# A change to a kernel

A Trainium2 kernel in raw Bass for eight cores. Each change is traced through the code before it is run; then its result is given, and at the end why.

## The inputs

The reference program's inputs, by name, type and shape, before any split over the cores:

~~~text
x: float32 [4, 64, 64, 128]
L0_conv_kernel_f: float32 [1, 1, 128, 16]
L0_conv_kernel_g: float32 [1, 1, 128, 16]
L0_conv_kernel_h: float32 [1, 1, 128, 128]
L0_conv_gamma: float32 [1]
L1_conv_gamma: float32 [1]
L2_conv_ln1_g: float32 [128]
L2_conv_ln1_b: float32 [128]
L2_conv_qkv_w: float32 [128, 384]
L2_conv_qkv_b: float32 [384]
L2_conv_rpb: float32 [4, 13, 13]
L2_conv_proj_w: float32 [128, 128]
L2_conv_proj_b: float32 [128]
L2_conv_ln2_g: float32 [128]
L2_conv_ln2_b: float32 [128]
L2_conv_fc1_w: float32 [128, 512]
L2_conv_fc1_b: float32 [512]
L2_conv_fc2_w: float32 [512, 128]
L2_conv_fc2_b: float32 [128]
L3_conv_W1: float32 [3, 3, 128, 128]
L3_conv_b1: float32 [128]
L3_conv_W2: float32 [3, 3, 128, 256]
L3_conv_b2: float32 [256]
L3_conv_Wq: float32 [128, 4]
L3_conv_bq: float32 [4]
L3_conv_Wk: float32 [128, 4]
L3_conv_bk: float32 [4]
L3_conv_Wv: float32 [128, 16]
L3_conv_bv: float32 [16]
L3_conv_W3: float32 [128, 128]
L3_conv_b3: float32 [128]
~~~

## The kernel

This version passes the check below. Parts that the changes do not touch are left out, as marked.

~~~python
from contextlib import ExitStack
import numpy as np
import concourse.bass as bass
import concourse.mybir as mybir
F32 = mybir.dt.float32
F32R = mybir.dt.float32r
BF16 = mybir.dt.bfloat16
ACT = mybir.ActivationFunctionType
ALU = mybir.AluOpType
AX = mybir.AxisListType
P = 128
BATCH = 4
CORES = 8
HW = 64
C = 128
N = HW * HW
TILES = N // P
CHUNK = 512
CHUNKS = N // CHUNK
# ... lines 20 to 24 left out
    def ps(self, name, shape, dt=F32):
# ... lines 26 to 50 left out
def column_softmax_attention(nc, x, x_tok, w_fg, w_h, masks, gamma, early):
    RING = 6
# ... lines 53 to 57 left out
    QUARTER = 1024
# ... lines 59 to 61 left out
    with ExitStack() as ctx:
# ... lines 63 to 81 left out
        score_ps = [mem.ps(f"score{i}", [P, QUARTER]) for i in range(2)]
# ... lines 83 to 90 left out
        rounded_ready, stacked = mem.sem("rounded_ready"), mem.sem("stacked")
# ... lines 92 to 96 left out
        exp_ready = mem.sem("exp_ready")
# ... lines 98 to 108 left out
        def _(sp):
# ... lines 110 to 120 left out
            sp.wait_ge(stacked, 2)
            early.load(sp)
        @block.tensor
        def _(pe):
            pe.wait_ge(ident_in, 16)
            def scores(t):
                for q in range(QUARTERS):
                    i = t * QUARTERS + q
                    pe.wait_ge(score_copied, i + 1)
                    for half in range(QUARTER // CHUNK):
                        a, rows = q * QUARTER + half * CHUNK, slice(HALF * half, HALF * half + HALF)
                        mm = pe.matmul(score_ps[i % 2][:, half * CHUNK:(half + 1) * CHUNK],
# ... lines 133 to 135 left out
            def values(pair):
                pe.wait_ge(exp_ready, GROUP * (pair + 1))
# ... lines 138 to 147 left out
            def turn(g):
                pe.wait_ge(x_in[[start <= g < end for start, end in LOADS].index(True)], 32)
# ... lines 150 to 154 left out
            def turn_out(g):
                pe.wait_ge(value_added, (PAIRS - 1) * CHUNKS + g + 5)
                pe.wait_ge(out_step, g + 1)
                for k in range(4):
                    t = 4 * g + k
                    mm = pe.transpose(score_ps[g % 2][:, k * P:(k + 1) * P], value[:, t * P:(t + 1) * P], ident[:, :])
# ... lines 161 to 165 left out
            for g in range(CHUNKS):
                pe.wait_ge(x_copied, g + 1)
                if g >= 2:
                    pe.wait_ge(stacked, 2 * (g - 1))
                for n in range(2):
                    mm = pe.matmul(score_ps[g % 2][:, n * CHUNK:(n + 1) * CHUNK], fg_w[:, n, :], x_ch[:, g * CHUNK:(g + 1) * CHUNK],
# ... lines 172 to 183 left out
            pe.wait_ge(stacked, 2 * CHUNKS)
            for t in range(LEAD_TILES):
                for q, _ in enumerate(scores(t)):
# ... lines 187 to 189 left out
            for pair in range(PAIRS):
                ahead = range(GROUP * pair + LEAD_TILES, min(GROUP * (pair + 1) + LEAD_TILES, TILES))
                steps = (step for t in ahead for step in scores(t))
                for c, _ in enumerate(values(pair)):
# ... lines 194 to 203 left out
        def _(act):
# ... lines 205 to 207 left out
            def round_parts(g):
                act.wait_ge(fg_made, g + 1)
                if g >= DEPTH:
                    act.wait_ge(stacked, 2 * (g - DEPTH + 1))
                act.activation(rounded[:, g % DEPTH, :, :].rearrange("p n c -> p (n c)"), score_ps[g % 2][:, :], ACT.Copy).then_inc(rounded_ready, 1)
# ... lines 213 to 220 left out
            for t in range(TILES):
# ... lines 222 to 226 left out
                act.activation(exps[:, slot, :], exps[:, slot, :], ACT.Exp, bias=neg_max[:, slot:slot + 1],
                               accum_out=total[:, slot:slot + 1]).then_inc(exp_ready, 1)
        @block.vector
        def _(dve):
# ... lines 231 to 235 left out
            def take_quarter(t, q):
                i, slot = t * QUARTERS + q, t % RING
                dve.wait_ge(scored, i + 1)
                dve.tensor_scalar(exps[:, slot, q * QUARTER:(q + 1) * QUARTER], score_ps[i % 2][:, :], 1.0, None,
# ... lines 240 to 244 left out
            def scale_h(t):
                slot = t % RING
                dve.wait_ge(exp_ready, t + 1)
# ... lines 248 to 260 left out
            def stack(g):
                dve.wait_ge(rounded_ready, g + 1)
                dve.sem_inc(waited, 1)
                for n, out in enumerate((f_stack, g_stack)):
                    dve.scalar_tensor_tensor(out[:, g * CHUNK:(g + 1) * CHUNK], rounded[:, g % DEPTH, n, :].bitcast(F32), mask[:, n:n + 1],
                                             score_ps[g % 2][:, n * CHUNK:(n + 1) * CHUNK], ALU.mult, ALU.add).then_inc(stacked, 1)
            for g in range(CHUNKS):
                stack(g)
            def add_residual(g):
                dve.wait_ge(out_turned, g + 1)
                dve.scalar_tensor_tensor(out_tok[:, 4 * g:4 * g + 4, :].rearrange("p t c -> p (t c)"),
                                         score_ps[g % 2][:, 0:CHUNK], gamma_col[:, 0:1],
# ... lines 273 to 293 left out
def cosine_attention(nc, y, y_stored, q_tokens, out_tokens, early, bias, bias_table, bias_in, dense, dense_cleared):
# ... lines 295 to 300 left out
    RING = 5
    PLAIN = 3
    LEAD = 4
    STEPS = IQ * JT
    BANKS = 4
    with ExitStack() as ctx:
# ... lines 307 to 338 left out
        energy_made, exp_ready = mem.sem("energy_made"), mem.sem("exp_ready")
# ... lines 340 to 352 left out
        def exps(i):
            return kept_tile(*divmod(i, JT)) if is_kept(i) else plain[:, PLAIN_STEPS.index(i) % PLAIN, :]
        def split_before(i):
            n = 0 if is_kept(i) else PLAIN_STEPS.index(i)
# ... lines 357 to 364 left out
        works = first_works + [("scale", c) for c in range(IQ)]
        DIAG = 2
        HAT = 3
# ... lines 368 to 382 left out
        def _(pe):
            early.wait(pe)
            pe.wait_ge(ones_ready, 1)
            def energy(i):
# ... lines 387 to 389 left out
                pe.wait_ge(exp_ready, i + 1)
# ... lines 391 to 414 left out
            def begin(work):
                w = works.index(work)
# ... lines 417 to 428 left out
            def scale(c):
                ps = begin(("scale", c))
# ... lines 431 to 437 left out
            for i in range(LEAD):
                energy(i)
            for i in range(STEPS):
                if i + LEAD < STEPS:
                    energy(i + LEAD)
                if i == STEPS - 1:
                    scale(0)
                    scale(1)
                value(i)
            for c in range(2, IQ):
                scale(c)
        @block.scalar
        def _(act):
            act.sem_inc(exp_ready, BANKS)
# ... lines 452 to 454 left out
            def square_tokens(w):
                n = works.index(("turn", w))
# ... lines 457 to 464 left out
            def keep_spread(c):
                n = works.index(("spread", c))
# ... lines 467 to 481 left out
            act.activation(warm[:, :], ones[:, 0:1], ACT.Exp)
            for i in range(STEPS):
# ... lines 484 to 486 left out
                act.activation(exps(i), energy_ps[i % BANKS][:, :], ACT.Exp if direct(i) else ACT.Copy,
                               accum_out=sums[:, jt, iq:iq + 1]).then_inc(exp_ready, 1)
            act.wait_ge(value_step, STEPS + RING)
            for k in range(KT):
                act.activation(out_cols[:, k, (IQ - 1) * CHUNK:], value_ps[k][:, :], ACT.Copy, scale=gamma_col[:, 0:1]).then_inc(value_taken, 1)
        @block.vector
        def _(dve):
# ... lines 494 to 509 left out
            def unit_columns(c):
                cols, first = slice(c * CHUNK, (c + 1) * CHUNK), HAT * c
                dve.wait_ge(length_ready, c + 1)
                if c > 0:
                    dve.wait_ge(hat_step, first)
                dve.tensor_tensor(hat[:, :, :], q_cols[:, :, cols], length[:, c:c + 1, :].to_broadcast([P, KT, CHUNK]),
                                  ALU.mult).then_inc(hat_step, 1)
                dve.wait_ge(hat_step, first + 1)
                dve.tensor_copy(hat_high[:, :, cols], hat[:, :, :]).then_inc(hat_step, 1)
                dve.wait_ge(hat_step, first + 2)
                dve.tensor_tensor(hat_low[:, :, cols], hat[:, :, :], hat_high[:, :, cols].bitcast(F32), ALU.subtract).then_inc(hat_step, 1)
            def token_low(w):
                n, tiles = works.index(("turn", w)), slice(2 * w, 2 * w + 2)
# ... lines 523 to 538 left out
            for i in range(STEPS):
# ... lines 540 to 542 left out
                dve.wait_ge(exp_ready, i + BANKS + 1)
# ... lines 544 to 553 left out
            def finish(c):
                w = works.index(("scale", c))
# ... lines 556 to 571 left out
SIDE = 8
# ... lines 573 to 589 left out
def pieces(u):
    runs = [(0, EDGE), (EDGE, SIDE - EDGE)] if u == 0 else [(0, SIDE - EDGE), (SIDE - EDGE, EDGE)] if u == BLOCKS - 1 else [(0, SIDE)]
    out = []
    for i, n in runs:
        x = SIDE * u + i
        out.append((i, n, window_start(x), window_start(x + 1) - window_start(x) if x + 1 < HW else 0, class_of(x), class_of(x + 1) - class_of(x)))
    return out
def grid(first, *dims):
    return bass.AP(first.tensor, first.offset, [list(first.ap[0])] + [list(d) for d in dims])
def neighbourhood_attention(nc, x, x_stored, x_tok, res, res_mean_var, v_dram, early, bias, bias_in, dense, dense_cleared):
    RING = 4
# ... lines 601 to 606 left out
    with ExitStack() as ctx:
# ... lines 608 to 631 left out
        maxima = mem.sb("maxima", [P, RING, SIDE])
        sums = mem.sb("sums", [P, RING, SIDE])
        inverse = mem.sb("inverse", [P, RING, SIDE])
        score_ps = [mem.ps(f"score{i}", [P, CHUNK]) for i in range(2)]
# ... lines 636 to 649 left out
        less_ready, exp_ready, sum_ready, inverse_ready = mem.sem("less_ready"), mem.sem("exp_ready"), mem.sem("sum_ready"), mem.sem("inverse_ready")
# ... lines 651 to 662 left out
        pre_uses.append(("keys", 7))
# ... lines 664 to 698 left out
        def _(pool):
# ... lines 700 to 704 left out
            for g in range(1, CHUNKS):
                if g in CLEAR_LATE:
                    pool.memset(dense_of(CLEAR_LATE[g]), 0.0).then_inc(dense_cleared, 1)
                pool.wait_ge(pre_copied, pre_uses.index(("turn", g)) + 1)
# ... lines 709 to 714 left out
            def subtract_maxima(k):
                s = k % RING
                pool.wait_ge(max_ready, k + 1)
                pool.tensor_tensor(logits[:, s, :, :], logits[:, s, :, :], maxima[:, s, :, None].to_broadcast([P, SIDE, KEYS]),
                                   ALU.subtract).then_inc(less_ready, 1)
            def weight(k):
                s, u = k % RING, k % BLOCKS
                pool.wait_ge(inverse_ready, k + 1)
                if k >= BLOCKS:
                    for made in turn_made:
                        pool.wait_ge(made, bank_uses.index(("unit", k - BLOCKS)) + 1)
# ... lines 726 to 738 left out
        def _(pe):
            early.wait(pe)
            for w, (use, g) in enumerate(pre_uses):
                ps = turn_ps[w % 4]
                if w >= 4:
                    pe.wait_ge(pre_copied, w - 3)
                    before, h = pre_uses[w - 4]
                    if before == "keys":
                        pe.wait_ge(k_split, h + 1)
                if use == "turn":
# ... lines 749 to 752 left out
                else:
                    pe.wait_ge(pre_copied, pre_uses.index(("turn", g)) + 1)
# ... lines 755 to 764 left out
            pe.matmul(score_ps[0][:, 0:HW], qkv_w[:, 0:C], x_sum[:, :], start=True, stop=True).then_inc(q_made, 1)
            pe.wait_ge(v_copied, CHUNKS)
            pe.wait_ge(k_split, CHUNKS)
            def scores(group, half):
# ... lines 769 to 772 left out
                for m in range(PER_GROUP):
                    b = PER_GROUP * group + m
                    y0 = region_start(b)
                    for step, (q, k) in enumerate(PARTS):
                        mm = pe.matmul(score_ps[half][:, 0:SPAN * REACH], q_diag[:, q, b * P:(b + 1) * P], k_img[k][:, x0:x0 + SPAN, y0:y0 + REACH],
                                       start=(m == 0 and step == 0), stop=(m == PER_GROUP - 1 and step == len(PARTS) - 1))
                mm.then_inc(scored, 1)
            def bank_free(use, j):
                n = bank_uses.index(use)
# ... lines 782 to 791 left out
            def values(k):
# ... lines 793 to 795 left out
                for used in turn_used:
                    pe.wait_ge(used, bank_uses.index(("unit", k)) + 1)
# ... lines 798 to 828 left out
        def _(act):
# ... lines 830 to 835 left out
            def normalise(k):
                act.wait_ge(shift_ready, k)
                for t in range(*GROUPS[k]):
                    act.activation(n_tok[:, t, :], x_tok[:, t, :], ACT.Identity, scale=std[:, t:t + 1], bias=shift[:, t:t + 1]).then_inc(x_normed, 1)
            act.activation(warm[:, :], eps[:, :], ACT.Sqrt)
            deviations(0)
            for w, (use, g) in enumerate(pre_uses):
                cols = slice(g * CHUNK, (g + 1) * CHUNK)
                act.wait_ge(pre_made, w + 1)
                if use == "turn":
                    act.activation(x_ch[:, cols], turn_ps[w % 4][:, :], ACT.Identity, scale=col[:, 0:1], bias=col[:, 1:2]).then_inc(pre_copied, 1)
# ... lines 847 to 851 left out
            act.activation(warm[:, :], eps[:, :], ACT.Exp)
            for stored in v_stored:
                act.wait_ge(stored, 16)
            def take_turned(k):
                n = bank_uses.index(("unit", k)) + 1
# ... lines 857 to 868 left out
            for i in range(UNITS + 3):
                if 2 <= i < UNITS + 2:
                    take_turned(i - 2)
                if i < UNITS:
                    s = i % RING
                    act.wait_ge(less_ready, i + 1)
                    act.activation(logits[:, s, :, :], logits[:, s, :, :], ACT.Exp).then_inc(exp_ready, 1)
# ... lines 876 to 882 left out
        def _(dve):
            early.wait(dve)
            for k, (start, end) in enumerate(GROUPS):
# ... lines 886 to 901 left out
            def split_keys(g):
                cols, w = slice(g * CHUNK, (g + 1) * CHUNK), pre_uses.index(("keys", g))
# ... lines 904 to 911 left out
            def make_queries():
                dve.wait_ge(small_ready, 2)
                dve.wait_ge(q_made, 1)
                dve.tensor_scalar(q_full[:, :], score_ps[0][:, 0:HW], SCALE, q_bias[:, 0:1], ALU.mult, ALU.add).then_inc(q_step, 1)
# ... lines 916 to 935 left out
            def add_bias(k):
# ... lines 937 to 943 left out
                for i, n, start, step, cls, cls_step in pieces(u):
                    at = (start - SPAN_START[half]) * REACH
                    dve.tensor_tensor(logits[:, s, i:i + n, :], grid(score_ps[half][:, at:at + 1], (REACH * step, n), (1, KEYS)),
                                      grid(bias[:, group, cls, 0:1], (KEYS * cls_step, n), (1, KEYS)), ALU.add).then_inc(biased, 1)
            def take_maxima(k):
                s = k % RING
                dve.wait_ge(biased, pieces_until(k))
                dve.tensor_reduce(maxima[:, s, :], logits[:, s, :, :], AX.X, ALU.max).then_inc(max_ready, 1)
            def invert_sums(k):
                s = k % RING
                dve.wait_ge(exp_ready, k + 1)
# ... lines 955 to 957 left out
            def take_turned(k):
                dve.wait_ge(turn_made[3], bank_uses.index(("unit", k)) + 1)
# ... lines 960 to 962 left out
            def add_projected(group):
                n = bank_uses.index(("project", group)) + 1
# ... lines 965 to 970 left out
            def res_stats(b):
                dve.wait_ge(turn_used[b % 4], bank_uses.index(("project", b // 4)) + 1)
# ... lines 973 to 998 left out
def mlp(nc, h_tok, mean_var, res, w_fc1, w_fc2, early, ahead):
    F = HID // P
    with ExitStack() as ctx:
# ... lines 1002 to 1079 left out
        def _(act):
# ... lines 1081 to 1087 left out
            def copy_turned(g):
# ... lines 1089 to 1091 left out
                act.activation(n_ch[:, g % 2, :], turn_ps[g % 2][:, :], ACT.Identity,
                               scale=col[:, 0:1], bias=col[:, 1:2]).then_inc(n_ready, 1)
# ... lines 1094 to 1146 left out
TAPS = 9
PW = HW + 2
PADS = 8
class GatedConstants:
# ... lines 1151 to 1162 left out
    def load(self, sp, w_stage):
        first = TAPS * C
        staged = {"w1": w_stage[:, 0:first].rearrange("p (t c) -> p t c", c=C), "w2": w_stage[:, first:].rearrange("p (t c) -> p t c", c=2 * C)}
        for n, source in self.sources.items():
            if n in staged:
                sp.dma_start(staged[n], source.rearrange("t p c -> p t c")).then_inc(self.const_in, 16)
            else:
                sp.dma_start(self.tile[n][:], source).then_inc(self.const_in, 16)
    def split_high(self, dve, w_stage):
        dve.wait_ge(self.const_in, 16 * self.CONSTS)
        dve.tensor_copy(self.w_high[:, :], w_stage[:, :]).then_inc(self.const_ready, 1)
        dve.tensor_copy(self.ident_bf[:, :], self.ident[:, :]).then_inc(self.const_ready, 1)
        dve.tensor_copy(self.tri_bf[:, :, :], self.tile["tri"][:, :, :]).then_inc(self.const_ready, 1)
    def split_low(self, dve, w_stage):
        dve.wait_ge(self.const_ready, 1)
        dve.tensor_tensor(self.w_low[:, :], w_stage[:, :], self.w_high[:, :].bitcast(F32), ALU.subtract).then_inc(self.const_ready, 1)
def gated_conv_attention(nc, x, work_tok, y, early, ahead):
    ROWS = CHUNK // HW
    PER = CHUNK // P
    DV = 16
    VE = DV + 1
    SCALE4 = 0.25
    OWN = TILES // 2
    OWN_CHUNKS = OWN // PER
    OWN_PER = PER // 2
    MX = CHUNKS + 1
    FLOOR = -1e10 / SCALE4
    RING = 6
    HALVES = 4
# ... lines 1192 to 1197 stand in the diff
        work = work_tok[:, :, :].rearrange("p t c -> p (t c)")
        c3_ring = work[:, 0:OWN * P]
        c3_own = work[:, OWN * P:N]
        qk = mem.sb("qk", [P, 2, CHUNK])
        part = mem.sb("part", [P, 2, CHUNK], BF16)
        q_stack = mem.sb("q_stack", [P, OWN * P], BF16)
        k_stack = mem.sb("k_stack", [P, N], BF16)
        v_row = mem.sb("v_row", [P, TILES * 2 * VE + P - 2 * VE])
        v_full = v_row[:, 0:TILES * 2 * VE].rearrange("p (t d) -> p t d", d=2 * VE)
        v_sum = v_full[:, :, 0:DV]
        v_ext = mem.sb("v_ext", [P, TILES, 2 * VE], F32R)
        exps = mem.sb("exps", [P, RING, CHUNK])
        exps_high = mem.sb("exps_high", [P, HALVES, CHUNK], F32R)
        exps_low = mem.sb("exps_low", [P, HALVES, CHUNK], F32R)
        low = exps[:, 0:3, :]
        gate = exps[:, 3:5, :]
        conv_out = gate
        sum_sb = mem.sb("sum_sb", [P, 2, CHUNK])
        x_pairs = x[:, :, :].rearrange("p (t s) c -> p s t c", s=2)
        out_tok = x_pairs[:, 0, :, :]
        maxima = mem.sb("maxima", [P, OWN, MX])
        neg_max = mem.sb("neg_max", [P, OWN])
        max_row = mem.sb("max_row", [OWN, 2, P])
        max_parts = mem.sb("max_parts", [OWN, 2, 3, P], BF16)
# ... lines 1222 to 1230 left out
        score_ps = [mem.ps(f"score{i}", [P, CHUNK]) for i in range(3)]
# ... lines 1232 to 1238 left out
        part_ready, rest_ready, stacked = mem.sem("part_ready"), mem.sem("rest_ready"), mem.sem("stacked")
        v_step, v_ready = mem.sem("v_step"), mem.sem("v_ready")
        first_made, first_used = mem.sem("first_made"), mem.sem("first_used")
        maxima_cleared, max_step = mem.sem("maxima_cleared"), mem.sem("max_step")
        max_stacked = [mem.sem(f"max_stacked{i}") for i in range(2)]
        score_made, exp_ready = mem.sem("score_made"), mem.sem("exp_ready")
        high_ready = {e: mem.sem(f"{e}_high_ready") for e in ("dve", "act")}
        low_ready_count = mem.sem("exps_low_ready")
        summed, sum_copied = mem.sem("summed"), mem.sem("sum_copied")
        w3_made, w3_ready = mem.sem("w3_made"), mem.sem("w3_ready")
        res_ready, inverse_step, out_step, out_ready = mem.sem("res_ready"), mem.sem("inverse_step"), mem.sem("out_step"), mem.sem("out_ready")
        waited = mem.waited()
        block = ctx.enter_context(nc.Block())
        y_v = y.rearrange("(t p) c -> p t c", p=P)
        KEYS_PER = 2 * PER
        SECOND = [(c, m) for c in range(OWN_CHUNKS) for m in range(KEYS_PER * (c + 1))]
        def masked_tile(c, m):
            return max(0, m - KEYS_PER * c) // 2
        starts = [SECOND.index((c, 0)) for c in range(1, OWN_CHUNKS)]
        TAKE_AT, MIX_AT, OUTPUT_AT = ([s + d for s in starts] for d in (5, 7, 13))
        def key_chunks(t):
            return (2 * t + 2 + PER - 1) // PER
        def first_width(t, c):
            return min(CHUNK, (2 * t + 2) * P - c * CHUNK)
# ... lines 1263 to 1270 stand in the diff
        def share(entries, k, n):
            return entries[len(entries) * k // n:len(entries) * (k + 1) // n]
        gate_first, value_first = [[] for _ in range(CHUNKS + 1)], [[] for _ in range(CHUNKS)]
        for g in range(CHUNKS - 1):
# ... lines 1275 to 1280 stand in the diff
            return c3_ring[:, g % PER * CHUNK:(g % PER + 1) * CHUNK]
        def project_uses(g):
            return [(name, g) for name in STACKS]
        begun = [("x", 0), ("x", 1), ("x", 2)]
        for g in range(CHUNKS):
            begun += [("conv1", g)] + ([("x", g + 3)] if g + 3 < CHUNKS else [])
        finished = list(begun)
        for g in range(CHUNKS):
            projected = project_uses(g - 1) if g > 0 else []
            values = [("v", g - 1)] if g > 0 else []
            begun += [("gate", g)] + projected + values + [("a", g)]
            finished += projected + [("gate", g)] + values + [("a", g)]
        rest = project_uses(CHUNKS - 1) + [("v", CHUNKS - 1)]
        for c in range(OWN_CHUNKS):
            rest += [("values", c), ("sums", c), ("skip", c)]
        begun += rest
        finished += rest
        owner = lambda use: "act" if use[0] in ("conv1", "gate", "q", "k") else "dve"
        copies = {e: [use for use in finished if owner(use) == e] for e in ("act", "dve")}
        def bank_of(use):
            return work_ps[begun.index(use) % 3]
        def made(eng, use):
            eng.wait_ge(work_made, finished.index(use) + 1)
        def copied(eng, use):
            e = owner(use)
            eng.wait_ge(act_copied if e == "act" else dve_copied, copies[e].index(use) + 2)
        SPLIT = [i for i, (c, m) in enumerate(SECOND) if m % 3 != 0]
        MADE_BY = {name: [i for i in SPLIT if SECOND[i][1] % 3 == kind] for name, kind in (("act", 1), ("dve", 2))}
        def split_step(i):
            return SECOND[i][1] % 3 != 0
        def high_name(i):
            return "act" if SECOND[i][1] % 3 == 1 else "dve"
        def high_made(eng, i):
            eng.wait_ge(high_ready[high_name(i)], MADE_BY[high_name(i)].index(i) + 1)
        def low_made(eng, i):
            eng.wait_ge(low_ready_count, SPLIT.index(i) + 1)
        def full_exps(i):
            c, m = SECOND[i]
            return exps[:, i % RING, masked_tile(c, m) * P:CHUNK]
        def half_of(ring, i):
            c, m = SECOND[i]
            return ring[:, SPLIT.index(i) % HALVES, masked_tile(c, m) * P:CHUNK]
        def high_half(eng, name, i):
            if not split_step(i) or high_name(i) != name:
                return
            eng.wait_ge(exp_ready, i + 4)
            if SPLIT.index(i) >= HALVES:
                eng.wait_ge(summed, SPLIT[SPLIT.index(i) - HALVES] + 1)
            high, full = half_of(exps_high, i), full_exps(i)
            copy = eng.tensor_copy(high, full) if name == "dve" else eng.activation(high, full, ACT.Copy)
            copy.then_inc(high_ready[name], 1)
        def low_half(dve, i):
# ... lines 1333 to 1335 left out
            dve.tensor_tensor(half_of(exps_low, i), full_exps(i), half_of(exps_high, i).bitcast(F32), ALU.subtract).then_inc(low_ready_count, 1)
        @block.sync
        def _(sp):
            for k, (first, end) in enumerate(GROUPS):
                sp.wait_ge(max_step, 6 * k + 6)
                for r in range(3):
                    sp.dma_start(q_stack[32 + r:33 + r, first * P:end * P], max_parts[0:end - first, k, r, :]).then_inc(max_stacked[k], 16)
# ... lines 1343 to 1366 left out
        def _(pe):
# ... lines 1368 to 1371 left out
            def begin(use):
                u = begun.index(use)
# ... lines 1374 to 1382 left out
                for t in range(TAPS):
                    dy, dx = divmod(t, 3)
                    w = slice(weight(t), weight(t) + C)
                    rows, cols = slice(ROWS * g + dy, ROWS * g + dy + ROWS), slice(dx, dx + HW)
                    mm = split_product(pe, ps[:, :], (w_high[:, w], w_low[:, w]), (high[:, rows, cols], low[:, rows, cols]),
                                       t == 0, t == TAPS - 1)
                    if t == TAPS - 1:
                        mm.then_inc(work_made, 1)
                    yield t
            def project(g):
                for name in STACKS:
                    ps = begin((name, g))
                    if name == "q":
                        pe.wait_ge(own_step, 2 * g + 2)
                        w, columns = w_q, c3_own[:, g * WIDTH["q"]:(g + 1) * WIDTH["q"]]
                    else:
                        copied(pe, ("a", g))
                        w, columns = w_k, c3(g)
                    pe.matmul(ps[:, 0:WIDTH[name]], w[:, :], columns, start=True, stop=True).then_inc(work_made, 1)
            def project_values(g):
                ps = begin(("v", g))
                copied(pe, ("a", g))
                for m in range(PER):
                    mm = pe.matmul(ps[:, m * P:(m + 1) * P], c3(g)[:, m * P:(m + 1) * P], w_v[:, :], start=True, stop=True)
# ... lines 1407 to 1414 stand in the diff
                    pe.transpose(ps[0:end - start, 0:P], neg_max[:, start:end], ident[:, :]).then_inc(first_made, 1)
                    return
                pe.wait_ge(stacked, t // OWN_PER + 1)
                wide = first_width(t, c)
                last = c == key_chunks(t) - 1
                mm = pe.matmul(ps[:, 0:wide], q_stack[:, t * P:(t + 1) * P], k_stack[:, c * CHUNK:c * CHUNK + wide],
                               start=True, stop=not last)
                if last:
                    mm = pe.matmul(ps[:, wide - 2 * P:wide], ident_bf[:, :], tri_bf[:, 0:2, :].rearrange("p s k -> p (s k)"),
                                   start=False, stop=True)
                mm.then_inc(first_made, 1)
            pe.wait_ge(dve_copied, 1)
            for g in range(3):
                turn(g)
            for g in range(CHUNKS):
                ps = begin(("conv1", g))
                pe.wait_ge(elu_ready, g + 1)
                for t in convolve(ps, elu_high, elu_low, lambda t: t * C, g):
                    if t == 5:
                        pe.wait_ge(elu_ready, min(g + 2, CHUNKS))
                if g + 3 < CHUNKS:
                    turn(g + 3)
            for g in range(CHUNKS):
                ps = begin(("gate", g))
                pe.wait_ge(conv_ready, min(g + 2, CHUNKS) + 2)
                for t in convolve(ps, conv_high, conv_low, lambda t: TAPS * C + 2 * C * t + C, g):
                    if t == PROJECT_TAP and g > 0:
                        project(g - 1)
                    for i in share(gate_first[g], t, TAPS):
                        first(i)
                ps = begin(("a", g))
                for t in convolve(ps, conv_high, conv_low, lambda t: TAPS * C + 2 * C * t, g):
                    if t == VALUE_TAP and g > 0:
                        project_values(g - 1)
                    if t >= TAPS - HEAD_TAPS:
                        for i in share(value_first[g], t - (TAPS - HEAD_TAPS), HEAD_TAPS):
                            first(i)
            for i in share(left_first, 0, 3):
                first(i)
            project(CHUNKS - 1)
            project_values(CHUNKS - 1)
# ... lines 1456 to 1465 stand in the diff
                starts_at = [start for start, _ in GROUPS]
# ... lines 1467 to 1474 stand in the diff
                               start=True, stop=not diagonal)
                if diagonal:
                    mm = pe.matmul(ps[:, skip:skip + P], ident_bf[:, :], tri_bf[:, 2 + m % 2, :], start=False, stop=True)
                mm.then_inc(score_made, 1)
            def values(i):
# ... lines 1480 to 1485 stand in the diff
                    pe.wait_ge(exp_ready, i + 4)
                    pe.matmul(sum_ps[c % 2][:, skip:CHUNK], v_row[:, m * 2 * VE:m * 2 * VE + P], full_exps(i), start=(m == 0), stop=last,
                              skip_group_check=True).then_inc(summed, 1)
                    return
                low_made(pe, i)
                out = sum_ps[c % 2][0:2 * VE, skip:CHUNK]
                pe.matmul(out, v_ext[:, m, :], half_of(exps_low, i), start=False, stop=False, skip_group_check=True)
                pe.matmul(out, v_ext[:, m, :], half_of(exps_high, i), start=False, stop=last, skip_group_check=True).then_inc(summed, 1)
            def mix(c):
                pe.wait_ge(sum_copied, c + 3)
                tiles = [slice(m * P, (m + 1) * P) for m in range(PER)]
                ps = begin(("values", c))
                for m in range(PER):
                    mm = pe.matmul(ps[:, tiles[m]], sum_sb[:, c % 2, tiles[m]], w3_sum[:, :], start=True, stop=True)
                mm.then_inc(work_made, 1)
                ps = begin(("sums", c))
                for m in range(PER):
                    mm = pe.matmul(ps[:, m:m + 1], sum_sb[:, c % 2, tiles[m]], sum_col[:, :], start=True, stop=True)
                mm.then_inc(work_made, 1)
                ps = begin(("skip", c))
                for m in range(PER):
                    t = PER * c + m
                    mm = pe.transpose(ps[:, tiles[m]], c3_own[:, t * P:(t + 1) * P], ident[:, :])
                mm.then_inc(work_made, 1)
            for i in range(LEAD):
                scores(i)
            for i, (c, m) in enumerate(SECOND):
# ... lines 1513 to 1518 stand in the diff
        @block.scalar
        def _(act):
            act.sem_inc(act_copied, 1)
            act.sem_inc(exp_ready, 3)
            act.wait_ge(const_in, 16 * CONSTS)
            act.wait_ge(pads_ready, PADS)
            act.activation(warm[:, :], ident[:, 0:1], ACT.Exp)
            def exp_low(g):
                act.wait_ge(low_ready, g + 1)
                act.activation(low[:, g % 3, :], low[:, g % 3, :], ACT.Exp).then_inc(low_exp, 1)
            def stack(g):
                before = 2 * len(STACKS) * g
                for name in STACKS:
                    n = "qk".index(name)
                    made(act, (name, g))
                    act.activation(qk[:, n, 0:WIDTH[name]], bank_of((name, g))[:, 0:WIDTH[name]], ACT.Identity, bias=col[:, 3 + n:4 + n]).then_inc(act_copied, 1)
                for step in range(2):
                    for k, name in enumerate(STACKS):
                        n = "qk".index(name)
                        if step == 0:
                            copied(act, (name, g))
                        else:
                            act.wait_ge(rest_ready, before + k + 1)
                        act.activation(part[:, n, 0:WIDTH[name]], qk[:, n, 0:WIDTH[name]], ACT.Copy).then_inc(part_ready, 1)
                act.wait_ge(rest_ready, before + 2 * len(STACKS))
                act.activation(q_stack[:, g * WIDTH["q"]:(g + 1) * WIDTH["q"]], qk[:, 0, 0:WIDTH["q"]], ACT.Copy)
                act.activation(k_stack[:, g * CHUNK:(g + 1) * CHUNK], qk[:, 1, :], ACT.Copy).then_inc(stacked, 1)
            for g in range(3):
                exp_low(g)
            for g in range(CHUNKS):
                made(act, ("conv1", g))
                act.wait_ge(conv_ready, g + 1)
                act.activation(conv_out[:, g % 2, :], bank_of(("conv1", g))[:, :], ACT.Identity, bias=col[:, 0:1]).then_inc(act_copied, 1)
                copied(act, ("conv1", g))
                act.activation(conv_high[:, 1 + ROWS * g:1 + ROWS * g + ROWS, 1:1 + HW],
                               conv_out[:, g % 2, :].rearrange("p (y x) -> p y x", x=HW), ACT.Copy).then_inc(conv_high_ready, 1)
                if g + 3 < CHUNKS:
                    exp_low(g + 3)
            for g in range(CHUNKS):
                if g > 0:
                    stack(g - 1)
                made(act, ("gate", g))
                if g >= 2:
                    copied(act, ("a", g - 2))
                else:
                    act.wait_ge(conv_ready, CHUNKS + 1 + g)
                act.activation(gate[:, g % 2, :], bank_of(("gate", g))[:, :], ACT.Sigmoid, bias=col[:, 2:3]).then_inc(act_copied, 1)
            stack(CHUNKS - 1)
            for i, (c, m) in enumerate(SECOND):
                skip = masked_tile(c, m) * P
                act.wait_ge(score_made, i + 1)
                if i >= RING and split_step(i - RING):
# ... lines 1571 to 1577 stand in the diff
        @block.vector
        def _(dve):
            dve.sem_inc(dve_copied, 1)
            dve.sem_inc(conv_ready, 2)
            dve.sem_inc(first_used, 3)
            dve.sem_inc(sum_copied, 2)
            dve.wait_ge(const_in, 16 * CONSTS)
            dve.wait_ge(w3_made, 1)
            dve.tensor_copy(w3_sum[:, :], sum_ps[0][:, 0:C]).then_inc(w3_ready, 1)
            dve.wait_ge(pads_ready, PADS)
            def low_part(g):
                made(dve, ("x", g))
                dve.tensor_scalar(low[:, g % 3, :], bank_of(("x", g))[:, :], 0.0, None, ALU.min).then_inc(low_ready, 1)
            def elu(g):
                rows = slice(1 + ROWS * g, 1 + ROWS * g + ROWS)
                image = low[:, g % 3, :].rearrange("p (y x) -> p y x", x=HW)
                dve.wait_ge(low_exp, g + 1)
                dve.tensor_scalar(low[:, g % 3, :], low[:, g % 3, :], -1.0, None, ALU.add).then_inc(low_less, 1)
                dve.wait_ge(low_less, g + 1)
                dve.sem_inc(waited, 1)
                dve.scalar_tensor_tensor(low[:, g % 3, :], bank_of(("x", g))[:, :], 0.0, low[:, g % 3, :],
                                         ALU.max, ALU.add).then_inc(dve_copied, 1)
                copied(dve, ("x", g))
                dve.tensor_copy(elu_high[:, rows, 1:1 + HW], image).then_inc(elu_high_ready, 1)
                dve.wait_ge(elu_high_ready, g + 1)
                dve.tensor_tensor(elu_low[:, rows, 1:1 + HW], image, elu_high[:, rows, 1:1 + HW].bitcast(F32),
# ... lines 1604 to 1610 stand in the diff
                    dve.tensor_reduce(maxima[:, t, c:c + 1], ps[:, 0:wide], AX.X, ALU.max).then_inc(first_used, 1)
                    for k, (start, end) in enumerate(GROUPS):
                        if t == end - 1 and c == key_chunks(t) - 1:
                            dve.wait_ge(first_used, i + 4)
                            dve.tensor_reduce(neg_max[:, start:end], maxima[:, start:end, :], AX.X, ALU.max,
                                              negate=True).then_inc(max_step, 1)
                    return
                rows = slice(0, GROUPS[c][1] - GROUPS[c][0])
                dve.tensor_copy(max_row[rows, c, :], ps[rows, 0:P]).then_inc(first_used, 1)
                dve.wait_ge(first_used, i + 4)
                for k in range(3):
                    if k > 0:
                        dve.tensor_tensor(max_row[rows, c, :], max_row[rows, c, :], max_parts[rows, c, k - 1, :],
                                          ALU.subtract).then_inc(max_step, 1)
                        dve.wait_ge(max_step, 6 * c + 2 * k + 1)
                    dve.tensor_copy(max_parts[rows, c, k, :], max_row[rows, c, :]).then_inc(max_step, 1)
                    dve.wait_ge(max_step, 6 * c + 2 * k + 2)
            def subtract_parts(g, step):
                before = 2 * len(STACKS) * g
                for k, name in enumerate(STACKS):
                    n, cols = "qk".index(name), slice(0, WIDTH[name])
                    dve.wait_ge(part_ready, before + len(STACKS) * step + k + 1)
                    dve.sem_inc(waited, 1)
                    dve.scalar_tensor_tensor(qk[:, n, cols], part[:, n, cols], col[:, 5 + 2 * n + step:6 + 2 * n + step], qk[:, n, cols],
# ... lines 1635 to 1643 left out
            def split_values(g):
# ... lines 1645 to 1651 left out
                dve.tensor_tensor(v_ext[:, tiles, VE:VE + DV], v_sum[:, tiles, :], v_ext[:, tiles, 0:DV].bitcast(F32),
                                  ALU.subtract).then_inc(v_ready, 1)
# ... lines 1654 to 1658 left out
            dve.memset(maxima[:, :, :], FLOOR).then_inc(maxima_cleared, 1)
# ... lines 1660 to 1665 left out
                    low_part(g + 3)
                rows = slice(1 + ROWS * g, 1 + ROWS * g + ROWS)
                dve.wait_ge(conv_high_ready, g + 1)
                dve.tensor_tensor(conv_low[:, rows, 1:1 + HW], conv_out[:, g % 2, :].rearrange("p (y x) -> p y x", x=HW),
                                  conv_high[:, rows, 1:1 + HW].bitcast(F32), ALU.subtract).then_inc(conv_ready, 1)
            for g in range(CHUNKS):
                if g > 0:
                    for k in range(3):
                        for i in share(gate_first[g], k, 3):
                            maximum(i)
                        if k < 2:
                            subtract_parts(g - 1, k)
                    split_values(g - 1)
                    for i in value_first[g]:
                        maximum(i)
                made(dve, ("a", g))
                copied(dve, ("gate", g))
                dve.sem_inc(waited, 1)
                dve.scalar_tensor_tensor(c3(g), bank_of(("a", g))[:, :], col[:, 1:2], gate[:, g % 2, :],
                                         ALU.add, ALU.mult).then_inc(dve_copied, 1)
                select_own(g)
            for k in range(3):
                for i in share(left_first, k, 3):
                    maximum(i)
# ... lines 1690 to 1697 stand in the diff
            def output(c):
                s = c % 2
                made(dve, ("sums", c))
                dve.tensor_scalar(inverse[:, s, :], bank_of(("sums", c))[:, 0:PER], 1e-10, None, ALU.add).then_inc(inverse_step, 1)
                dve.wait_ge(inverse_step, 2 * c + 1)
                dve.reciprocal(inverse[:, s, :], inverse[:, s, :]).then_inc(inverse_step, 1)
                dve.wait_ge(inverse_step, 2 * c + 2)
                dve.wait_ge(res_ready, c + 1)
                dve.sem_inc(waited, 1)
                for m in range(PER):
                    t = PER * c + m
                    dve.scalar_tensor_tensor(out_tok[:, t, :], bank_of(("values", c))[:, m * P:(m + 1) * P], inverse[:, s, m:m + 1],
                                             out_tok[:, t, :], ALU.mult, ALU.add).then_inc(out_step, 1)
                dve.wait_ge(out_step, PER * c + PER)
                dve.sem_inc(dve_copied, 2)
                made(dve, ("skip", c))
                out = out_tok[:, PER * c:PER * c + PER, :]
                dve.tensor_tensor(out, out, bank_of(("skip", c))[:, :].rearrange("p (t c) -> p t c", c=C), ALU.add).then_inc(dve_copied, 1)
                copied(dve, ("skip", c))
                dve.sem_inc(out_ready, 1)
            for i, (c, m) in enumerate(SECOND):
# ... lines 1719 to 1724 stand in the diff
                    output(OUTPUT_AT.index(i))
            low_half(dve, len(SECOND) - 1)
            take(OWN_CHUNKS - 1)
            output(OWN_CHUNKS - 1)
def program(nc, a, out):
    def scratch(name, shape):
        return nc.dram_tensor(name, shape, F32, kind="Internal").ap()
    y1, v = (scratch(n, (N, C)) for n in ("l1_y", "l2_v"))
    with ExitStack() as ctx:
        whole = Memory(nc, ctx, "whole")
        tok_a, tok_b = whole.sb("tok_a", [P, TILES, C]), whole.sb("tok_b", [P, TILES, C])
        h_mean_var = whole.sb("h_mean_var", [P, TILES, 2])
        y1_stored = whole.sem("y1_stored")
        early = Early(whole, {n: a[n] for n in ("ident", "l1_gamma", "l2a_w_qkv", "l2a_w_proj", "l2a_cols", "l2a_rows", "l2b_cols", "l2b_row")})
        column_softmax_attention(nc, a["x"].rearrange("y x c -> (y x) c"), tok_a, a["l0_w_fg"], a["l0_w_h"], a["l0_masks"], a["l0_gamma"], early)
        with ExitStack() as attention:
            both = Memory(nc, attention, "l1_l2a")
            bias, bias_in = both.sb("bias", [P, ROW_GROUPS, CLASSES, KEYS]), both.sem("bias_in")
            dense, dense_cleared = both.sb("dense", [P, CLEARED_EARLY, SIDE, 2 * KEYS]), both.sem("dense_cleared")
            cosine_attention(nc, y1.rearrange("(i j) c -> i j c", j=HW), y1_stored, tok_a, tok_b, early, bias, a["l2a_bias"], bias_in, dense, dense_cleared)
            neighbourhood_attention(nc, y1, y1_stored, tok_b, tok_a, h_mean_var, v, early, bias, bias_in, dense, dense_cleared)
        ahead = GatedConstants(Memory(nc, ctx, "l3_ahead"), early.tile["ident"], {n[3:]: a[n] for n in a if n.startswith("l3_")})
        mlp(nc, tok_a, h_mean_var, tok_b, a["l2b_w_fc1"], a["l2b_w_fc2"], early, ahead)
        gated_conv_attention(nc, tok_b, tok_a, out, early, ahead)
def bias_layout(rpb):
    out = np.full((PER_GROUP, HEADS, SIDE, ROW_GROUPS, CLASSES, WIN, REACH), MASKED, np.float32)
    for cls, x in enumerate([*range(EDGE), EDGE, *range(HW - EDGE, HW)]):
# ... lines 1752 to 1781 left out
def l3(I):
    k = lambda n: I['L3_conv_' + n]
    C = 128
# ... lines 1785 to 1832 left out
~~~

## The check

Each version is built for the chip and then run in the instruction-level simulator with its race detector on. The run must end, and the outputs must be finite and agree with the reference within bounds. A version can fail by a data race, a semaphore race, a deadlock, NaN or inf, wrong values, a read of memory that it has not written, or a refusal by the build. The simulator fills memory that was never written with NaN and refuses most reads of bytes that still belong to an earlier tile.

## Change 1, to the kernel above

~~~diff
--- before.py
+++ after.py
@@ -1192,6 +1192,7 @@
     LEAD = 6
     GROUPS = [(0, OWN - PER), (OWN - PER, OWN)]
     HEAD_TAPS = 4
+    LATE_FROM, LATE_STEPS, LATE_ENTRIES = 3, 3, 2
     PROJECT_TAP, VALUE_TAP = 3, 4
     with ExitStack() as ctx:
         mem = Memory(nc, ctx, "l3")
@@ -1263,8 +1264,9 @@
         FIRST, first_of = [], []
         for g in range(CHUNKS):
             entries = [(t, k) for t in range(OWN_PER * g, OWN_PER * (g + 1)) for k in range(key_chunks(t))]
+            if g == CHUNKS - 2:
+                entries.insert(2, ("maxima", 0))
             if g == CHUNKS - 1:
-                entries.insert(2, ("maxima", 0))
                 entries.append(("maxima", 1))
             first_of.append([len(FIRST) + e for e in range(len(entries))])
             FIRST += entries
@@ -1275,6 +1277,22 @@
             cut = len(first_of[g]) * HEAD_TAPS // (HEAD_TAPS + TAPS) if g + 2 < CHUNKS else len(first_of[g]) // 2 + 1
             value_first[g + 1], gate_first[g + 2] = first_of[g][:cut], first_of[g][cut:]
         left_first = gate_first[CHUNKS]
+        late_first = {}
+        for k, i in enumerate(first_of[CHUNKS - 1]):
+            late_first.setdefault(LATE_FROM + LATE_STEPS * k // LATE_ENTRIES, []).append(i)
+        score_uses = [("first", i) for i in range(first_of[CHUNKS - 1][0])] + [("score", i) for i in range(LEAD)]
+        for i in range(len(SECOND)):
+            if i + LEAD < len(SECOND):
+                score_uses.append(("score", i + LEAD))
+            score_uses += [("first", j) for j in late_first.get(i, [])]
+        def score_bank(use):
+            return score_ps[score_uses.index(use) % 3]
+        def score_bank_free(pe, use):
+            u = score_uses.index(use)
+            if u >= 3:
+                before, j = score_uses[u - 3]
+                pe.wait_ge(first_used if before == "first" else exp_ready, j + 4)
+            return score_ps[u % 3]
         STACKS = ("q", "k")
         WIDTH = {"q": OWN_PER * P, "k": CHUNK}
         def c3(g):
@@ -1407,8 +1425,7 @@
                 mm.then_inc(work_made, 1)
             def first(i):
                 t, c = FIRST[i]
-                pe.wait_ge(first_used, i + 1)
-                ps = score_ps[i % 3]
+                ps = score_bank_free(pe, ("first", i))
                 if t == "maxima":
                     start, end = GROUPS[c]
                     pe.wait_ge(max_step, 6 * c + 1)
@@ -1456,10 +1473,6 @@
             for k in (1, 2):
                 for i in share(left_first, k, 3):
                     first(i)
-            for i in first_of[CHUNKS - 1]:
-                first(i)
-            pe.wait_ge(first_used, len(FIRST) + 3)
-            pe.wait_ge(v_ready, CHUNKS)
             pe.wait_ge(w3_ready, 1)
             def scores(i):
                 c, m = SECOND[i]
@@ -1467,8 +1480,9 @@
                 if m == 0 and PER * c in starts_at:
                     k = starts_at.index(PER * c)
                     pe.wait_ge(max_stacked[k], 48)
-                pe.wait_ge(exp_ready, i + 1)
-                ps = score_ps[i % 3]
+                if m == 0:
+                    pe.wait_ge(stacked, 2 * c + 2)
+                ps = score_bank_free(pe, ("score", i))
                 skip = masked_tile(c, m) * P
                 diagonal = m >= KEYS_PER * c
                 mm = pe.matmul(ps[:, skip:CHUNK], k_stack[:, m * P:(m + 1) * P], q_stack[:, c * CHUNK + skip:(c + 1) * CHUNK],
@@ -1480,6 +1494,7 @@
                 c, m = SECOND[i]
                 if m == 0:
                     pe.wait_ge(sum_copied, c + 1)
+                    pe.wait_ge(v_ready, 2 * c + 2)
                 skip = masked_tile(c, m) * P
                 last = m == KEYS_PER * c + KEYS_PER - 1
                 if not split_step(i):
@@ -1513,6 +1528,8 @@
                 values(i)
                 if i + LEAD < len(SECOND):
                     scores(i + LEAD)
+                for j in late_first.get(i, []):
+                    first(j)
                 if i in MIX_AT:
                     mix(MIX_AT.index(i))
             mix(OWN_CHUNKS - 1)
@@ -1571,7 +1588,7 @@
                     low_made(act, i - RING)
                 elif i >= RING:
                     act.wait_ge(summed, i - RING + 1)
-                act.activation(full_exps(i), score_ps[i % 3][:, skip:CHUNK], ACT.Exp, scale=SCALE4).then_inc(exp_ready, 1)
+                act.activation(full_exps(i), score_bank(("score", i))[:, skip:CHUNK], ACT.Exp, scale=SCALE4).then_inc(exp_ready, 1)
                 if i > 0:
                     high_half(act, "act", i - 1)
             high_half(act, "act", len(SECOND) - 1)
@@ -1604,7 +1621,7 @@
                                   ALU.subtract).then_inc(elu_ready, 1)
             def maximum(i):
                 t, c = FIRST[i]
-                ps = score_ps[i % 3]
+                ps = score_bank(("first", i))
                 dve.wait_ge(first_made, i + 1)
                 if t != "maxima":
                     wide = first_width(t, c)
@@ -1690,8 +1707,6 @@
                 if k < 2:
                     subtract_parts(CHUNKS - 1, k)
             split_values(CHUNKS - 1)
-            for i in first_of[CHUNKS - 1]:
-                maximum(i)
             def take(c):
                 dve.wait_ge(summed, SECOND.index((c, KEYS_PER * (c + 1) - 1)) + 1)
                 dve.tensor_copy(sum_sb[0:2 * VE, c % 2, :], sum_ps[c % 2][0:2 * VE, :]).then_inc(sum_copied, 1)
@@ -1719,6 +1734,8 @@
                 high_half(dve, "dve", i)
                 if i > 0:
                     low_half(dve, i - 1)
+                for j in late_first.get(i, []):
+                    maximum(j)
                 if i in TAKE_AT:
                     take(TAKE_AT.index(i))
                 if i in OUTPUT_AT:
~~~

### Trace

1. The diff, hunk by hunk.
   - Constants `LATE_FROM, LATE_STEPS, LATE_ENTRIES = 3, 3, 2`.
   - `("maxima", 0)` moves from the last chunk's entries to chunk 6's.
   - `late_first`, `score_uses`, `score_bank` and `score_bank_free` are new; they govern the three `score_ps` banks.
   - PE `first(i)` takes its bank by `score_uses` instead of `i % 3`.
   - The block of last-chunk `first` calls goes, with its waits `first_used >= len(FIRST) + 3` and `v_ready >= CHUNKS`.
   - `scores(i)` gains `stacked >= 2c+2` and the new bank rule.
   - `values(i)` gains `v_ready >= 2c+2`.
   - The PE second loop calls late `first(j)` after `scores(i + LEAD)`.
   - ACT's Exp and DVE's `maximum` read through `score_bank`.
   - DVE's last-chunk `maximum` calls move into its second loop, after `low_half(dve, i - 1)`.

2. Sizes. CHUNKS = 8, OWN = 16, PER = 4, OWN_PER = 2, OWN_CHUNKS = 4, KEYS_PER = 8. `SECOND` has 8+16+24+32 = 80 steps. `key_chunks(t)` = (2t+5)//4 gives 2(g+1) entries for chunk g. Chunks 0..5 hold FIRST 0..41. Chunk 6 now has 14+1 = 15 entries, 42..56. Chunk 7 has 16+1 = 17 entries, 57..73.

3. The moved maxima. Is `("maxima", 0)` (index 44) too early? PE waits `max_step, 1`, raised by DVE's `neg_max` reduce at the end of tile 11 (FIRST 41). That entry lies in `gate_first[7]`, while 44 lies in `value_first[7]` (the cut is 15//2+1 = 8), so both engines meet 41 first. The SP DMA waits `max_step >= 6`, by which time the first-pass scores of tiles 0..11 have been consumed and `stacked >= 6` was met. `max_step` still counts 1..6 for group 0 and 7..12 for group 1. This closes.

4. Bank order. `score_uses` lists FIRST 0..56, scores 0..5, and then for each i score i+6 followed by the late entries. PE issues `scores(i + LEAD)` and then `first(j)`, the same order. The previous user of a bank is released by `j + 4` on `first_used` or `exp_ready`, both pre-raised by 3, so the wait demands exactly entry j's consumer. For score 11 the uses before it are 9, f57, 10, f58, so it waits for f57, `first_used >= 61`. The bank counting holds.

5. Removed waits. `stacked >= 8` and `v_ready >= 8` were implied before.
   - Scores of c read `k_stack` tiles up to 8c+7, chunk 2c+1, and `q_stack` chunks 2c and 2c+1; `pe.wait_ge(stacked, 2 * c + 2)` covers both.
   - The unsplit product reads 128 columns of `v_row` from tile m, reaching tile m+3. For c = 0, m = 6 that is tile 9, beyond `v_ready >= 2`. For c = 2, m = 21 it is tile 24, in chunk 6. DVE executes `split_values(6)` before the `value_first[7]` maxima that PE has already waited on through `first_used`, and the Trainium skill states that VectorE's queue is strict FIFO. Chunk 7 (tiles 28 on) is reached only for c = 3, behind `v_ready >= 8`. No early read appears here.

6. Where the late entries fall. The key is 3 + 3k//2: k=0 gives 3, k=1 gives 4, k=2 gives 6, k=3 gives 7, and k=16 gives 27. Scores of c = 3 start at step 48, issued at i = 42, so `max_stacked[1]` comes well after entry 73. That distance is sufficient.

7. Can PE and DVE meet inside the second loop? The orders are:
   - PE at step i: `values(i)`, `scores(i + LEAD)`, then late `first(j)`.
   - DVE at step i: `high_half(dve, "dve", i)`, `low_half(dve, i - 1)`, then late `maximum(j)`.
   - `maximum(j)` begins with `dve.wait_ge(first_made, j + 1)`.
   - `values(i)` of a split step begins its products after `low_made(pe, i)`, which is `eng.wait_ge(low_ready_count, SPLIT.index(i) + 1)`.
   - The lower half of step i is issued by DVE at step i+1.

   Thus a late entry at a split step makes DVE wait for PE work queued behind a value product that needs DVE's next step.

8. First trip, i = 3: `SECOND[3] = (0, 3)` and 3 % 3 = 0, so it is unsplit. `values(3)` waits only for `exp_ready >= 7` and returns after its product. PE then issues score 9 and `first(57)`, whose bank needs Exp 7. Exp 7 waits for step 1's lower half, made by DVE at its step 2. `first_made` reaches 58 and DVE's `maximum(57)` proceeds. No cycle at this step.

9. Next trip, i = 4: `SECOND[4] = (0, 4)` and 4 % 3 = 1, so it is split. `SPLIT` starts [1, 2, 4, ...], so PE's `values(4)` needs `low_ready_count >= 3`. DVE up to and including step 4 has called `low_half` for 0..3, of which only 1 and 2 are split. The printed increment is one per split step, so the count is 2. DVE at step 4 now runs `maximum(58)`, waiting for `first_made >= 59`. PE's `first(58)` stands after `values(4)` and `scores(10)` in its program. PE waits for the third lower half; DVE issues it only at step 5, after `maximum(58)`.

10. Could anything open the cycle? ACT makes the upper half of step 4 but never increments `low_ready_count`. The bias increments printed for DVE (`dve_copied`, `conv_ready`, `first_used`, `sum_copied`) do not include it, and `low_made` has no offset for one. The lines left out at the head of `low_half` come before its one printed increment. The closing `low_half(dve, len(SECOND) - 1)` after the loop confirms that the lower half runs one step behind. TensorE's reordering pulls only LDWEIGHTS ahead and keeps matmuls in program order, as the Trainium skill states, and an unmet semaphore wait holds PE's later transposes and matmuls. Nothing opens it.

11. Other places. Step 7 (m = 7, 7 % 3 = 1) repeats the pattern. ACT's Exp reads through the same `score_bank`, with no mismatch.

12. Weighing: the banks, the moved maxima and the replaced `stacked` and `v_ready` waits hold. The cycle at i = 4 does not depend on timing: PE in `values(4)` needs `low_ready_count` 3 while DVE in `maximum(58)` needs `first_made` 59. The forecast is a deadlock on every schedule, before any output of this layer is complete.

Verdict before the run: it deadlocks (chance of passing: 3 in 100).

### Result

The version deadlocked.

~~~text
DeadlockException: Deadlock detected!
simulate(): machine quiescent with 19 timeline(s) still parked — deadlock:
  core 0 I-6600: parked on SemWait { wait: SyncWait { sync_type: semaphore, id: 239, ant_name: Some("l3_max_step"), wait_mode: sem_ge_imm, wait_value: Some(12), wait_reg: None }, receive_overhead_ns: 0 }
  core 0 I-7715: parked on SemWait { wait: SyncWait { sync_type: semaphore, id: 246, ant_name: Some("l3_exps_low_ready"), wait_mode: sem_ge_imm, wait_value: Some(3), wait_reg: None }, receive_overhead_ns: 29 }
  core 0 I-8442: parked on SemWait { wait: SyncWait { sync_type: semaphore, id: 242, ant_name: Some("l3_score_made"), wait_mode: sem_ge_imm, wait_value: Some(11), wait_reg: None }, receive_overhead_ns: 4 }
  core 0 I-9192: parked on SemWait { wait: SyncWait { sync_type: semaphore, id: 236, ant_name: Some("l3_first_made"), wait_mode: sem_ge_imm, wait_value: Some(59), wait_reg: None }, receive_overhead_ns: 7 }
[cut]
~~~

## Trying a fix

Step 9 of the trace found this fault. I-7715 (`l3_exps_low_ready`, 3) is PE in `values(4)`; I-9192 (`l3_first_made`, 59) is DVE in `maximum(58)`. I-8442 (Exp 10) and I-6600 (`l3_max_step`, 12) follow. Late maxima must come one DVE step later, after their step's lower half.

~~~diff
--- before.py
+++ after.py
@@ -1735,5 +1735,5 @@
                 if i > 0:
                     low_half(dve, i - 1)
-                for j in late_first.get(i, []):
+                for j in late_first.get(i - 1, []):
                     maximum(j)
                 if i in TAKE_AT:
~~~

DVE step 5 now issues `low_half(dve, 4)` before `maximum(58)`, so `values(4)` can finish; steps 7, 10 and the rest follow alike. A bank needs at most a maximum from two PE steps earlier: score 11 waits for f57, taken at DVE step 4. Entry 73 moves to step 28, well before score 48 at step 42. The risk is a race in left-out lines that the deadlock hid, such as one around the removed waits; the printed orders make it small. Chance of passing: 87 in 100.

The patched version passed the check.

The run confirms that the one-step delay removes the deadlock and that no race or wrong value stood behind it in the simulator; the version was not run on a chip. The patch cures the fault and keeps PE's interleaving; only each late maximum comes one DVE step later. Moving PE's `first(j)` ahead of `values(i)` is another place, but `score_uses` would have to follow that order; no run tested it.

## Why change 1 failed

The deciding rule comes from the code: DVE's lower half lags one step, and each engine meets its waits in program order. So, for a split step i, no DVE wait in front of `low_half(dve, i)` may need PE work that stands behind `values(i)`; that covers every DVE wait of step i.

In the kernel before the change, both engines ran the last chunk's `first` and `maximum` before these loops, so no such wait stood between two lower halves.

A chip would hang too: the waits are real, and the Trainium skill lets TensorE pull only LDWEIGHTS ahead, with matmuls in program order.

The trace in hindsight. The forecast was right, and step 9 decided it. The ten scores made before the stop (0 to 9) also fit the ACT wait in the message.

On one wording in step 5: `v_ready >= 8` was also waited for outright before, by the removed `pe.wait_ge(v_ready, CHUNKS)`; the step's conclusion stands.

Step 10 partly rested on the left-out head of `low_half`; PE's parked wait in the message settles that doubt. Step 6 argued from distance; the wait `max_stacked[k], 48` is what orders that read. The bank rotation and the replaced `stacked` and `v_ready` waits are the same in the patched version, which passed the check.

To carry over. When work is interleaved into two engines' loops at the same step number, check whether one engine hands over its result a step late, and whether the new wait stands in front of that handover while its producer stands behind the matching wait on the other engine.
